# A change to a kernel

A Trainium2 kernel in raw Bass. Each change is traced through the code before it is run; then its result is given, and at the end why.

## The inputs

The reference program's inputs, by name, type and shape:

~~~text
x: float32 [64, 64, 128]
ctx_1024: float32 [64, 64, 128]
g_xattn: float32 [1]
g_ffn: float32 [1]
L0_ffn_shared_w1: float32 [512, 128]
L0_ffn_shared_w2: float32 [128, 512]
L0_ffn_experts_w1: float32 [8, 512, 128]
L0_ffn_experts_w2: float32 [8, 128, 512]
L0_ffn_gate_w: float32 [8, 128]
~~~

## The kernel

This version passes the check below. Parts that the changes do not touch are left out, as marked.

~~~python
import concourse.bass as bass
from concourse import mybir
from contextlib import ExitStack
def flamingo_gated_moe(nc, xP, ctxT, g_both, sw1T, sw2T, w1T, w2T, gateT, outP):
    f32 = mybir.dt.float32
    bf16 = mybir.dt.bfloat16
    i32 = mybir.dt.int32
    u32 = mybir.dt.uint32
    ALU = mybir.AluOpType
    ACT = mybir.ActivationFunctionType
    AX = mybir.AxisListType.X
    ds = bass.ds
    P = 128
    S = 64
    D = 128
    T = xP.shape[1]
    H = sw1T.shape[1]
    E = gateT.shape[1]
    K = 2
    TILES = T // P
    HC = H // P
    G = 4
    GROUPS = TILES // G
    GW = G * D
    EPS = 1e-5
    PARTS = 2
    GB = 4
    GC = 6
    STAGES = 3
    STAGE_TILES = (K * GB * G, (GROUPS - GB) * G, (GROUPS - GB) * G)
# ... lines 31 to 34 left out
    def whole_pairs(tiles):
        return -(-(tiles * P - E * (2 * P - 1)) // (2 * P))
# ... lines 37 to 40 left out
    GC_DONE = FIRST_DONE + (GC - GB) * G
# ... lines 42 to 46 left out
    ID, TOP, AT = D, D + 1, D + 1 + RANKED
# ... lines 48 to 53 left out
    X_SETS = 3
    T_AHEAD = 6
    COMBINE_AT = FIRST_DONE + 3
    UNITS = 2 * HC
# ... lines 58 to 63 stand in the diff
    set_from = {blocks[0]: s for s, blocks in enumerate(sets)}
    WEIGHTS = PAIRS + USED - FULL
    def weights_of(b):
        return b // 2 if b < FULL else b - PAIRS
# ... lines 68 to 74 left out
    def earlier(b, banks):
# ... lines 76 to 81 left out
    load_of = [next(i for i, (a, b) in enumerate(LOADS) if a <= g < b) for g in range(GROUPS)]
    stack = ExitStack()
    with stack:
# ... lines 85 to 88 left out
        x_dram = nc.dram_tensor("expert_rows", ((E + 1) * REGION, ROW), f32, kind="Internal").ap()
        y_dram = nc.dram_tensor("y_rows", (K * T + PADS * P, D), f32, kind="Internal").ap()
        y_by_token = [y_dram[k * T:(k + 1) * T, :].rearrange("(p c) d -> p (c d)", p=P) for k in range(K)]
        xres = sb("xres", [P, T])
        kT = sb("kT", [D, T])
        nT = sb("nT", [D, T])
        n = sb("n", [P, TILES, ROW])
        pad = sb("pad", [P, PADS, ROW])
        sw1 = sb("sw1", [D, H])
        sw2 = sb("sw2", [P, HC * D])
        w2 = sb("w2", [P, E * HC * D])
        w1_ring = sb("w1_ring", [D, W_RING, H])
        gT = sb("gT", [D, E])
# ... lines 102 to 104 left out
        before = sb("before", [P, P], bf16)
# ... lines 106 to 113 left out
        tanh_g = sb("tanh_g", [P, 2])
        stats = sb("stats", [P, 2, 2, G, 6])
        mv = sb("mv", [P, GROUPS + 3, 2, G, 2])
        var_eps = sb("var_eps", [P, GROUPS + 3, 2, G])
        rstd = sb("rstd", [P, GROUPS + 3, 2, G])
        shift = sb("shift", [P, GROUPS + 3, 2, G])
        neg_mean = sb("neg_mean", [P, GROUPS + 3, 2, G])
        half_bits = sb("half_bits", [P, 2, 2, G], i32)
        square = sb("square", [P, 2, 2, G])
        minus_half = sb("minus_half", [P, G])
# ... lines 124 to 127 left out
        scores = sb("scores", [P, 2, GW])
# ... lines 129 to 135 left out
        slot = sb("slot", [P, TILES, K], i32)
# ... lines 137 to 172 left out
        bank = [stack.enter_context(nc.psum_tensor(f"bank{i}", [P, 512], f32)) for i in range(8)]
        ps_s, ps_q, ps_n = bank[0], bank[1], bank[2]
# ... lines 175 to 177 left out
        ps_so, ps_sup = [bank[4], bank[7]] * (GROUPS // 2), [bank[5], bank[6]]
# ... lines 179 to 194 left out
        stats1_part = sem("stats1_part")
        stats1_done = sem("stats1_done")
        shift1_done = sem("shift1_done")
        q_done = sem("q_done")
        attn_psum = sem("attn_psum")
        x1_done = sem("x1_done")
        stats2_part = sem("stats2_part")
        stats2_done = sem("stats2_done")
        rstd2_done = sem("rstd2_done")
        shift2_done = sem("shift2_done")
        pairs_done = sem("pairs_done")
        n_done = sem("n_done")
# ... lines 207 to 238 left out
        y_loaded = [[sem(f"y_loaded{k}_{g}") for g in range(GROUPS)] for k in range(K)]
# ... lines 240 to 242 left out
        def at_least(eng, semaphore, value):
            if value > 0:
                eng.wait_ge(semaphore, value)
        def last_of(s):
            return sets[s][-1] + 1
        def stage_of(g, k):
            return 0 if g < GB else 1 + k
        def ps_up(b):
            return bank[bank_of(b, UP_BANKS)]
        def ps_y(b):
            return bank[bank_of(b, Y_BANKS)][:, 0:D]
        def group(g):
            return slice(g * GW, (g + 1) * GW)
        def tile(g, t):
# ... lines 257 to 262 stand in the diff
            return g + 2, 0
        def units_of(step):
            return range(UNTIL[step - 1] if step else 0, UNTIL[step])
        block = stack.enter_context(nc.Block())
        @block.sync
        def _(sp):
            for i, (a, b) in enumerate(LOADS):
                if i == 2:
                    sp.wait_ge(x_in[1], 16)
                sp.dma_start(xres[:, a * GW:b * GW], xP[:, a * GW:b * GW]).then_inc(x_in[i], 16)
                if i >= 2:
                    sp.dma_start(kT[:, a * GW:b * GW], ctxT[:, a * GW:b * GW]).then_inc(ctx_in[i], 16)
# ... lines 275 to 277 left out
            for half in range(2):
                cols = slice(half * E * H // 2, (half + 1) * E * H // 2)
                sp.dma_start(w2[:, cols], w2T[:, cols]).then_inc(w2_in, 16)
# ... lines 281 to 289 left out
            def load_w1(i):
# ... lines 291 to 296 left out
                at_least(sp, up_psum, last_with(first_of(i - W_RING)) + 1 if i >= W_RING else 0)
                sp.dma_start(w1_ring[:, slot_w], w1T[:, ds(at, H)]).then_inc(w1_in[slot_w], 16)
            def load_x(s):
                at_least(sp, xT_psum, s - X_SETS + 1)
# ... lines 301 to 309 left out
            def load_y(k, g):
                sp.dma_start(second_rows[g] if k else kT[:, group(g)], y_by_token[k][:, group(g)]).then_inc(y_loaded[k][g], 16)
            def store(g):
                sp.wait_ge(out_done, g + 1)
                sp.dma_start(outP[:, group(g)], xres[:, group(g)]).then_inc(stored, 16)
# ... lines 315 to 322 left out
            for b in range(USED):
# ... lines 324 to 342 left out
                if 0 <= b - COMBINE_AT - 6 < GB:
                    store(b - COMBINE_AT - 6)
                if b == GC_DONE + 3:
                    y_complete(GC_DONE)
                    for g in range(GB, GC):
                        load_y(1, g)
            for g in range(GB, GC):
                store(g)
            y_complete(USED)
            for g in range(GC, GROUPS):
                load_y(1, g)
            for g in range(GC, GROUPS):
                store(g)
            sp.wait_ge(stored, 16 * GROUPS)
        @block.gpsimd
        def _(pool):
            step = [0]
            def chained(instruction):
                step[0] += 1
                instruction.then_inc(pool_steps, 1)
                pool.wait_ge(pool_steps, step[0])
            chained(pool.memset(minus_half[:, :], -0.5))
# ... lines 365 to 370 left out
            chained(pool.memset(mask[:, :], 1.0))
            chained(pool.affine_select(out=mask[:, :], in_=mask[:, :], compare_op=ALU.is_ge, fill=0.0,
                                       base=0, pattern=[[1, P]], channel_multiplier=-1))
# ... lines 374 to 389 stand in the diff
                                           base=0, pattern=[[1, P]], channel_multiplier=-1))
                chained(pool.memset(ones[:, :], 1.0))
                chained(pool.affine_select(out=not_before[:, :], in_=ones[:, :], compare_op=ALU.is_ge, fill=0.0,
                                           base=0, pattern=[[-1, P]], channel_multiplier=1))
                chained(pool.iota(n[:, :, ID], pattern=[[1, TILES]], base=0, channel_multiplier=TILES,
                                  allow_small_or_imprecise_dtypes=True))
                chained(pool.iota(expert_row[:, :], pattern=[[1, E]], base=0, channel_multiplier=0,
                                  allow_small_or_imprecise_dtypes=True))
                chained(pool.iota(region_share[:, :, :, :], pattern=[[0, PARTS], [REGION // P, E], [0, G]], base=0,
                                  channel_multiplier=0, allow_small_or_imprecise_dtypes=True))
                for h in range(KINDS - 1):
                    chained(pool.iota(region_row[:, h * E:(h + 1) * E], pattern=[[REGION, E]], base=0,
                                      channel_multiplier=0, allow_small_or_imprecise_dtypes=True))
                pool.memset(unused[:, 1:2], 0.0).then_inc(consts_ready, 1)
            def block_constants():
                chained(pool.iota(block_start[:, :], pattern=[[P, USED]], base=0, channel_multiplier=0,
                                  allow_small_or_imprecise_dtypes=True))
                chained(pool.memset(ones_s[:, :], 1.0))
                chained(pool.memset(expert_step[:, :], 1.0))
                chained(pool.memset(expert_step[:, :].rearrange("p (i e) -> p i e", e=E)[:, :, E - 1], float(1 - E)))
                chained(pool.memset(expert_step[:, SEGMENTS - 1:], 0.0))
                chained(pool.memset(starts[:, SEGMENTS:], float(E * REGION)))
                chained(pool.memset(capped[:, 0:1], 0.0))
                chained(pool.memset(pad[:, :, :], 0.0))
                chained(pool.memset(pad[:, :, AT:AT + RANKED], -1.0))
                chained(pool.iota(pad[:, :, ID], pattern=[[P, PADS]], base=K * T, channel_multiplier=1,
                                  allow_small_or_imprecise_dtypes=True))
                pool.memset(unused[:, 0:1], 0.0).then_inc(consts_ready, 1)
            def scatter_x(g, t, k):
                i = g * G + t
                pool.indirect_dma_start(out=x_dram[:, :],
                                        out_offset=bass.IndirectOffsetOnAxis(ap=slot[:, i, k:k + 1], axis=0),
# ... lines 422 to 441 stand in the diff
                pool.wait_ge(y_done, b + 1)
                pool.indirect_dma_start(out=y_dram[:, :],
                                        out_offset=bass.IndirectOffsetOnAxis(ap=dest[:, b:b + 1], axis=0),
                                        in_=y[:, j], in_offset=None).then_inc(scattered[j], 16)
            for b in range(USED):
                scatter_y(b)
                if b == 0:
                    pool.wait_ge(slots_done, GROUPS + 1)
# ... lines 450 to 452 left out
                elif b < FULL and b % 2 == 1:
                    pause()
        @block.scalar
        def _(act):
            act.dma_start(kT[:, 0:GW], ctxT[:, 0:GW]).then_inc(ctx_in[0], 16)
            act.dma_start(kT[:, GW:2 * GW], ctxT[:, GW:2 * GW]).then_inc(ctx_in[1], 16)
            act.dma_start(tanh_g[:, :], g_both).then_inc(g_in, 16)
            act.dma_start(gT[:, :], gateT).then_inc(gT_in, 16)
# ... lines 461 to 483 stand in the diff
            def after_units(some):
                for u in some:
                    g, j = divmod(u, UNITS)
                    if j % 2 == 0 and in_range(g):
                        i = HC * g + j // 2
                        act.wait_ge(sup_psum, i + 1)
                        at_least(act, sdown_done, g - 1)
                        act.activation(sT[:, g % 2, j // 2], ps_sup[i % 2][:, :], ACT.Silu).then_inc(sT_done, 1)
                    if j == UNITS - 1 and in_range(g - 1):
# ... lines 493 to 525 stand in the diff
                act.activation(tanh_gap[:, cols], gap[:, cols], ACT.Tanh, scale=0.5).then_inc(gate_done, 1)
                act.wait_ge(gate_done, 2 * s + 1)
                act.activation(gate[:, cols], tanh_gap[:, cols], ACT.Identity, bias=half_g[:, :], scale=half_g[:, :])\
                    .then_inc(gate_done, 1)
            def silu(b):
                act.wait_ge(up_psum, b + 1)
                at_least(act, y_psum, last_with(b - H_SLOTS) + 1 if b >= H_SLOTS else 0)
                act.activation(hT[:, b % H_SLOTS], ps_up(b)[:, :], ACT.Silu).then_inc(hT_done, 1)
            def evacuate_y(b):
                act.wait_ge(y_psum, b + 1)
                at_least(act, scattered[b % Y_RING], 16 * (b // Y_RING))
                act.wait_ge(gate_done, 2 * (set_of[b] + 1))
                act.activation(y[:, b % Y_RING], ps_y(b), ACT.Copy, scale=gate[:, b:b + 1]).then_inc(y_done, 1)
            after_units(range(*LEAD[0]))
            after_units(range(*LEAD[1]))
            silu(0)
            after_units(range(*LEAD[2]))
            silu(1)
            after_units(range(*LEAD[3]))
            for b in range(USED):
                if b in set_from:
                    set_gates(set_from[b])
                after_units(units_before(b))
# ... lines 549 to 555 left out
        @block.vector
        def _(dve):
            step = [0]
            def chained(instruction):
# ... lines 560 to 580 stand in the diff
                chained(dve.tensor_scalar(var, mv[:, slots, kinds, :, 1], EPS, None, ALU.add))
                chained(dve.tensor_scalar(bits, var.bitcast(i32), 1, None, ALU.logical_shift_right))
                chained(dve.tensor_scalar(out.bitcast(i32), bits, -1.0, float(0x5f3759df), ALU.mult, ALU.add))
                for _ in range(3):
                    chained(dve.tensor_tensor(sq, out, out, ALU.mult))
                    chained(dve.scalar_tensor_tensor(out=sq, in0=sq, scalar=-0.5, in1=var, op0=ALU.mult, op1=ALU.mult))
                    chained(dve.scalar_tensor_tensor(out=out, in0=sq, scalar=1.5, in1=out, op0=ALU.add, op1=ALU.mult))
                return dve.scalar_tensor_tensor(out=shift[:, slots, kinds], in0=mv[:, slots, kinds, :, 0], scalar=-1.0,
                                                in1=out, op0=ALU.mult, op1=ALU.mult)
# ... lines 590 to 608 stand in the diff
            def choose(g):
                tiles = slice(g * G, (g + 1) * G)
                if g == 0:
                    dve.wait_ge(consts_ready, 2)
# ... lines 613 to 620 left out
                chained(dve.tensor_tensor(pick[:, g],
                                          n[:, tiles, AT:AT + K].bitcast(u32).unsqueeze(3).to_broadcast([P, G, K, E]),
                                          expert_row[:, :].unsqueeze(1).unsqueeze(1).to_broadcast([P, G, K, E]),
                                          ALU.is_equal))
                apart = E if g < GB else PARTS * E
                if g < GB:
                    chained(dve.tensor_tensor(to_add[:, 0:E, 1:].rearrange("p e t -> p t e"), pick[:, g, :, 0], pick[:, g, :, 1],
                                              ALU.add))
# ... lines 629 to 631 left out
                dve.tensor_tensor_scan(so_far[:, 0:apart].rearrange("p e t -> p (e t)"),
                                       restart[:, 0:apart].rearrange("p e t -> p (e t)"),
                                       to_add[:, 0:apart].rearrange("p e t -> p (e t)"), 0.0, ALU.mult, ALU.add)\
                    .then_inc(so_far_done, 1)
            def place(g):
                tiles = slice(g * G, (g + 1) * G)
                apart = E if g < GB else PARTS * E
                dve.wait_ge(pos_psum, g + 1)
                if g == GC - 1:
                    chained(dve.tensor_copy(count_gc[:, :], ps_gc))
                if g == GB - 1:
                    chained(dve.tensor_copy(count_early[:, :], ps_early))
                at = ps_pos[:, 0:apart * G].rearrange("p (e t) -> p t e", t=G)
                if g < GB:
                    dve.tensor_tensor(placed[:, :, :, :], pick[:, g], at.unsqueeze(2).to_broadcast([P, G, K, E]), ALU.mult)\
                        .then_inc(pos_read, 1)
                else:
                    dve.tensor_tensor(placed[:, :, :, :].rearrange("p t k e -> p t (k e)"),
                                      pick[:, g].rearrange("p t k e -> p t (k e)"), at, ALU.mult).then_inc(pos_read, 1)
                dve.wait_ge(pos_read, g + 1)
                if g < GB:
                    dve.tensor_reduce(slot[:, tiles, :], placed[:, :, :, :], AX, ALU.max).then_inc(slots_done, 1)
                else:
                    dve.tensor_reduce(slot[:, tiles, 0], placed[:, :, 0, :], AX, ALU.max).then_inc(slots_done, 1)
                    chained(dve.tensor_reduce(second_at[:, (g - GB) * G:(g - GB + 1) * G], placed[:, :, 1, :], AX, ALU.max))
# ... lines 657 to 660 left out
            def place_second():
# ... lines 662 to 664 left out
                dve.tensor_tensor(slot[:, GB * G:, 1], second_at[:, :], offset[:, :], ALU.add).then_inc(slots_done, 1)
# ... lines 666 to 669 left out
            def look_up(lo, hi, segments, moved):
# ... lines 671 to 686 left out
                dve.tensor_scalar(weight_at[:, lo:hi], expert_of[0:1, lo:hi], float(E - 1), float(H), ALU.min, ALU.mult)\
                    .then_inc(tables_done, 1)
            def tables_early():
                dve.wait_ge(consts_ready, 3)
                chained(dve.tensor_copy(rows_i[:, 0:E], count_early[:, :]))
                whole_blocks(slice(0, E), P_SHIFT + 1)
                chained(dve.tensor_scalar(gain[:, 0:E], rows[:, 0:E], -1.0, float(REGION), ALU.mult, ALU.add))
                chained(dve.tensor_tensor_scan(upto[:, 0:E], ones_s[:, 0:E], rows[:, 0:E], 0.0, ALU.mult, ALU.add))
                look_up(0, EARLY, E, None)
            def early_rows():
                chained(dve.tensor_scalar(capped[:, 1:], upto[:, 0:E], float(EARLY * P), None, ALU.min))
                chained(dve.tensor_tensor(taken[:, :], capped[:, 1:], capped[:, 0:E], ALU.subtract))
                chained(dve.tensor_scalar(base[:, :], taken[:, 0:1], -float(EARLY * P), None, ALU.add))
                chained(dve.tensor_tensor(starts[:, 0:E], region_row[:, 0:E], taken[:, :], ALU.add))
            def tables_full():
                chained(dve.tensor_copy(rows_i[:, 0:E], count[:, 0:E]))
                whole_blocks(slice(0, E), P_SHIFT + 1)
# ... lines 704 to 706 left out
                chained(dve.tensor_tensor_scan(upto[:, 0:E], ones_s[:, 0:E], length[:, 0:E], float(EARLY * P), ALU.mult, ALU.add))
                look_up(EARLY, FULL, E, base[0:1, :])
            def region_ends():
                first, total = slice(0, E), slice(2 * E, 3 * E)
                chained(dve.tensor_copy(until[:, first], count[:, 0:E]))
                chained(dve.tensor_tensor(until[:, E:2 * E], count[:, 0:E], count_gc[:, :], ALU.add))
                chained(dve.tensor_tensor(until[:, total], count[:, 0:E], count[:, E:], ALU.add))
                dve.tensor_tensor(end_row[:, :], until[0:1, total], region_row[0:1, 0:E], ALU.add).then_inc(end_row_done, 1)
            def tables_rest():
                chained(dve.tensor_scalar(rows_i[:, E:], until[:, :], float(P - 1), None, ALU.add))
                whole_blocks(slice(E, SEGMENTS), P_SHIFT)
                chained(dve.tensor_tensor(length[:, E:], rows[:, E:], rows[:, 0:SEGMENTS - E], ALU.subtract))
                chained(dve.tensor_tensor(starts[:, E:SEGMENTS], region_row[:, :], rows[:, 0:SEGMENTS - E], ALU.add))
                chained(dve.tensor_tensor(gain[:, :], starts[:, 1:], starts[:, 0:SEGMENTS], ALU.subtract))
                chained(dve.tensor_tensor(gain[:, :], gain[:, :], length[:, :], ALU.subtract))
                chained(dve.tensor_tensor_scan(upto[:, :], ones_s[:, :], length[:, :], float(EARLY * P), ALU.mult, ALU.add))
                look_up(FULL, USED, SEGMENTS, base[0:1, :])
            dve.memset(warm[:, :], 0.0).then_inc(warm_ready, 1)
# ... lines 725 to 747 stand in the diff
                    if in_range(s + 2):
                        residual(s + 2)
                    place(s)
                    for g in (s + 4, s + 5):
                        if in_range(g):
                            statistics1(g)
                else:
                    if in_range(s + 2):
                        residual(s + 2)
                    if in_range(s + 1):
                        norms(slice(s + 3, s + 5), slice(0, 2) if in_range(s + 3) else slice(0, 1)).then_inc(pairs_done, 1)
                    choose(s)
                    if in_range(s + 3):
                        mask_scores(s + 3)
                    place(s)
                    if s == GB - 1:
                        tables_early()
            def evacuate_xT(s):
                blocks = len(sets[s])
                dve.wait_ge(xT_psum, s + 1)
                at_least(dve, up_psum, last_of(s - X_SETS) if s >= X_SETS else 0)
                dve.tensor_copy(xT[:, s % X_SETS, 0:blocks * P], ps_x[:, 0:blocks * P]).then_inc(xT_done, 1)
                cols = slice(sets[s][0], last_of(s))
                ring = slice(s % X_SETS * SET, s % X_SETS * SET + blocks)
                chained(dve.tensor_tensor(is_second[:, cols], x_ring[:, ring, AT + 1].bitcast(u32), expert_of[:, cols], ALU.is_equal))
                chained(dve.tensor_tensor(margin[:, cols], x_ring[:, ring, TOP], x_ring[:, ring, TOP + 1], ALU.subtract))
                chained(dve.scalar_tensor_tensor(out=dest[:, cols], in0=is_second[:, cols], scalar=float(T),
                                                 in1=x_ring[:, ring, ID], op0=ALU.mult, op1=ALU.add))
                chained(dve.tensor_scalar(side[:, cols], is_second[:, cols], -2.0, 1.0, ALU.mult, ALU.add))
                dve.tensor_tensor(gap[:, cols], side[:, cols], margin[:, cols], ALU.mult).then_inc(gap_done, 1)
            def add_first(g):
                dve.wait_ge(y_loaded[0][g], 16)
                dve.tensor_tensor(xres[:, group(g)], xres[:, group(g)], kT[:, group(g)], ALU.add).then_inc(half_done, 1)
            def add_second(g):
                dve.wait_ge(half_done, g + 1 + (g == LAST))
                dve.wait_ge(y_loaded[1][g], 16)
                dve.tensor_tensor(xres[:, group(g)], xres[:, group(g)], second_rows[g], ALU.add).then_inc(out_done, 1)
            for b in range(-T_AHEAD, USED):
# ... lines 786 to 797 left out
                if COMBINE_AT + 3 <= b < COMBINE_AT + 3 + GB:
                    add_first(b - COMBINE_AT - 3)
                    add_second(b - COMBINE_AT - 3)
            def add_last_shared():
                dve.wait_ge(sdown_done, GROUPS)
                dve.wait_ge(half_done, GROUPS)
                dve.scalar_tensor_tensor(out=xres[:, group(LAST)], in0=ps_last_so[:, :], scalar=tanh_g[:, 1:2],
                                         in1=xres[:, group(LAST)], op0=ALU.mult, op1=ALU.add).then_inc(half_done, 1)
            for g in range(GB, GROUPS):
                add_first(g)
            for g in range(GB, LAST):
# ... lines 809 to 812 left out
        def _(pe):
            def score(g):
                pe.wait_ge(ctx_in[load_of[g]], 16)
                if g == 0:
                    pe.wait_ge(consts_ready, 1)
                at_least(pe, scores_done, g)
                pe.matmul(ps_s[:, :], ident4[:, 0], ident4[:, :, :].rearrange("p t d -> p (t d)"), start=True, stop=False,
                          skip_group_check=True)
                for t in range(G):
                    k_t = kT[:, tile(g, t)]
                    last = pe.matmul(ps_s[:, t * P:(t + 1) * P], k_t, k_t, start=False, stop=(t == G - 1),
                                     skip_group_check=True)
# ... lines 825 to 836 stand in the diff
                    pe.wait_ge(n_done, G * g + t + 1)
                    last = pe.transpose(ps_n[:, t * P:(t + 1) * P], n[:, g * G + t, 0:D], ident[:, :])
                last.then_inc(nT_psum, 1)
            def logits(g):
                if g == 0:
                    pe.wait_ge(gT_in, 16)
                pe.wait_ge(nT_done, g + 1)
                at_least(pe, pos_read, g)
                for t in range(G):
                    last = pe.matmul(ps_logit[:, t * E:(t + 1) * E], nT[:, tile(g, t)], gT[:, :], start=True, stop=True)
                last.then_inc(logit_psum, 1)
            def positions(g):
                if g == 0:
                    pe.wait_ge(consts_ready, 2)
                pe.wait_ge(so_far_done, g + 1)
                apart = E if g < GB else PARTS * E
                out = ps_pos[:, 0:apart * G].rearrange("p (e t) -> p e t", t=G)
                pe.matmul(out, before[:, :], so_far[:, 0:apart, 1:], start=True, stop=False)
                pe.matmul(out, not_before[:, :], so_far[:, 0:apart, 0:G], start=False, stop=False)
                share = region_share[:, :, :, :].rearrange("p a e t -> p (a e) t")[:, 0:apart]
                last = pe.matmul(out, ones[:, :], share, start=False, stop=True)
                if g == GB - 1:
                    last = pe.matmul(ps_early, ones[:, :], so_far[:, 0:E, G], start=True, stop=True)
                if g == GC - 1:
                    last = pe.matmul(ps_gc, ones[:, :], so_far[:, E:, G], start=True, stop=True)
                last.then_inc(pos_psum, 1)
            def counts():
                pe.wait_ge(pos_read, GROUPS)
                pe.matmul(ps_pos[:, 0:PARTS * E], ones[:, :], so_far[:, :, G], start=True, stop=True)\
                    .then_inc(count_psum, 1)
            def shared_units(some):
                for u in some:
                    g, j = divmod(u, UNITS)
                    if j % 2 == 0 and in_range(g):
                        i = HC * g + j // 2
                        if i == 0:
                            pe.wait_ge(sw_in, 32)
                        at_least(pe, sT_done, i - 1)
                        pe.matmul(ps_sup[i % 2][:, :], sw1[:, j // 2 * P:(j // 2 + 1) * P], nT[:, group(g)],
                                  start=True, stop=True).then_inc(sup_psum, 1)
                    if j % 2 == 1 and in_range(g - 1):
                        t = j // 2
                        cols = slice(t * P, (t + 1) * P)
                        pe.wait_ge(sT_done, HC * g)
                        at_least(pe, shared_out, g - 2)
                        for c in range(HC):
                            last = pe.matmul(ps_so[g - 1][:, cols], sT[:, (g - 1) % 2, c, cols], sw2[:, c * D:(c + 1) * D],
                                             start=(c == 0), stop=(c == HC - 1))
                        if t == G - 1:
                            last.then_inc(sdown_done, 1)
            def keep_warm(times):
                for _ in range(times):
                    pe.matmul(ps_so[0][:, :], warm[:, 0:P], warm[:, :], start=True, stop=True)
# ... lines 890 to 916 stand in the diff
                early = 7 if s % 2 == 1 and in_range(s + 2) else 3
                shared_units(rest[:early])
                positions(s)
                if s == GROUPS - 1:
                    shared_units(rest[early:early + 2])
                    counts()
                    shared_units(rest[early + 2:])
                else:
                    shared_units(rest[early:])
            def transpose_rows(s):
                if s == 0:
                    pe.wait_ge(scores_done, GROUPS)
                at_least(pe, xT_done, s)
                for i, b in enumerate(sets[s]):
                    j = s % X_SETS * SET + i
                    earlier = sum(1 for r in range(s % X_SETS, s, X_SETS) if len(sets[r]) > i)
                    pe.wait_ge(x_loaded[j], 16 * (earlier + 1))
                    last = pe.transpose(ps_x[:, i * P:(i + 1) * P], x_ring[:, j, 0:D], ident[:, :])
                last.then_inc(xT_psum, 1)
# ... lines 936 to 938 left out
            def up(b):
                s = set_of[b]
                w = weights_of(b)
                pe.wait_ge(xT_done, s + 1)
                pe.wait_ge(w1_in[w % W_RING], 16 * (w // W_RING + 1))
# ... lines 944 to 950 stand in the diff
                    pe.wait_ge(sT_done, HC * LAST)
                i = first_of(w) - sets[s][0]
                width = 2 * P if b < FULL else P
                for j in range(H // width):
                    c = (b % 2) * (HC // 2) + j if b < FULL else j
                    last = pe.matmul(ps_up(b)[:, j * width:(j + 1) * width],
                                     w1_ring[:, w % W_RING, c * P:(c + 1) * P],
                                     xT[:, s % X_SETS, i * P:i * P + width], start=True, stop=True)
                last.then_inc(up_psum, 1)
# ... lines 960 to 964 left out
            def down(b):
                at = pe.snap(weight_reg[b % 4], min_val=0, max_val=(E - 1) * H)
                pe.wait_ge(hT_done, last_with(b) + 1)
                if earlier(b, Y_BANKS) >= 0:
                    pe.wait_ge(y_done, earlier(b, Y_BANKS) + 1)
                elif bank_of(b, Y_BANKS) == 3:
                    pe.wait_ge(count_read, 1)
                elif bank_of(b, Y_BANKS) == 7:
# ... lines 973 to 975 left out
                for c in range(HC):
                    last = pe.matmul(ps_y(b), hidden(b, c), w2[:, ds(at + c * D, D)],
                                     start=(c == 0), stop=(c == HC - 1))
                last.then_inc(y_psum, 1)
# ... lines 980 to 984 left out
            shared_units(range(*LEAD[0]))
            transpose_rows(1)
            shared_units(range(*LEAD[1]))
# ... lines 988 to 1009 left out
            pe.wait_ge(sT_done, HC * GROUPS)
            for t in range(G):
                cols = slice(t * P, (t + 1) * P)
                for c in range(HC):
                    last = pe.matmul(ps_last_so[:, cols], sT[:, LAST % 2, c, cols], sw2[:, c * D:(c + 1) * D],
                                     start=(c == 0), stop=(c == HC - 1))
            last.then_inc(sdown_done, 1)
def kernel(**inputs):
# ... lines 1018 to 1020 left out
    P = 128
    x = np.asarray(inputs["x"])
    B, S, D = x.shape
    T = B * S
    w1, w2 = np.asarray(inputs["L0_ffn_experts_w1"]), np.asarray(inputs["L0_ffn_experts_w2"])
    sw1, sw2 = np.asarray(inputs["L0_ffn_shared_w1"]), np.asarray(inputs["L0_ffn_shared_w2"])
    E, H, _ = w1.shape
# ... lines 1028 to 1047 left out
~~~

## The check

Each version is built for the chip and then run in the instruction-level simulator with its race detector on. The run must end, and the outputs must be finite and agree with the reference within bounds. A version can fail by a data race, a semaphore race, a deadlock, NaN or inf, wrong values, a read of memory that it has not written, or a refusal by the build. The simulator fills memory that was never written with NaN and refuses most reads of bytes that still belong to an earlier tile.

## Change 1, to the kernel above

~~~diff
--- before.py
+++ after.py
@@ -58,6 +58,7 @@
     UNTIL = (7, 14, 20, 27, 33, 40, 46, 52)
     LEAD = ((52, 54), (54, 56), (57, 58), (59, 60))
     LAST = GROUPS - 1
+    POWERS1, POWERS2 = 6, 4
     sets = [range(max(0, a), min(USED, a + SET)) for a in range(FULL % SET - SET, USED, SET)]
     SETS = len(sets)
     set_of = {b: s for s, blocks in enumerate(sets) for b in blocks}
@@ -257,6 +258,10 @@
             return slice(g * GW + t * D, g * GW + (t + 1) * D)
         def in_range(g):
             return 0 <= g < GROUPS
+        def tiles_of(g, half):
+            return range(G) if half is None else range(half * G // 2, (half + 1) * G // 2)
+        def count_of(g, half=None):
+            return half + 1 if half is not None else g + 2 if g >= 0 else 0
         def first(g):
             return g, 1
         def second(g):
@@ -374,16 +379,18 @@
             chained(pool.affine_select(out=mask[:, S:P], in_=mask[:, S:P], compare_op=ALU.is_ge, fill=0.0,
                                        base=-S, pattern=[[0, P - S]], channel_multiplier=1))
             pool.memset(unused[:, 0:1], 0.0).then_inc(consts_ready, 1)
-            def norm(slot_kind, done):
+            def norm(slot_kind, tiles, done):
                 slot, kind = slot_kind
-                chained(pool.tensor_tensor(rstd[:, slot, kind], var_eps[:, slot, kind], minus_half[:, :], ALU.pow))
-                pool.tensor_tensor(shift[:, slot, kind], neg_mean[:, slot, kind], rstd[:, slot, kind], ALU.mult).then_inc(done, 1)
-            def norm1(g):
-                pool.wait_ge(stats1_done, g + 1)
-                norm(first(g), shift1_done)
-            def norm2(g):
-                pool.wait_ge(stats2_done, g + 1)
-                norm(second(g), shift2_done)
+                t = slice(tiles[0], tiles[-1] + 1)
+                chained(pool.tensor_tensor(rstd[:, slot, kind, t], var_eps[:, slot, kind, t], minus_half[:, t], ALU.pow))
+                pool.tensor_tensor(shift[:, slot, kind, t], neg_mean[:, slot, kind, t], rstd[:, slot, kind, t], ALU.mult)\
+                    .then_inc(done, 1)
+            def norm1(g, half=None):
+                pool.wait_ge(stats1_done, count_of(g, half))
+                norm(first(g), tiles_of(g, half), shift1_done)
+            def norm2(g, half=None):
+                pool.wait_ge(stats2_done, count_of(g, half))
+                norm(second(g), tiles_of(g, half), shift2_done)
             def routing_constants():
                 chained(pool.memset(before[:, :], 1.0))
                 chained(pool.affine_select(out=before[:, :], in_=before[:, :], compare_op=ALU.is_gt, fill=0.0,
@@ -422,20 +429,30 @@
                                         in_=n[:, i, :], in_offset=None).then_inc(x_scattered[stage_of(g, k)], 16)
             def pause():
                 chained(pool.memset(spacer[:, :], 0.0))
-            norm1(0)
+            norm1(0, 0)
+            norm1(0, 1)
+            routing_constants()
+            norm2(0, 0)
+            norm2(0, 1)
             norm1(1)
-            routing_constants()
-            norm2(0)
             norm1(2)
             norm2(1)
-            norm1(3)
-            block_constants()
             for g in range(GROUPS):
                 pool.wait_ge(slots_done, g + 1)
                 for i, (t, k) in enumerate([(t, k) for t in range(G) for k in range(K if g < GB else 1)]):
                     scatter_x(g, t, k)
-                    if i % 2 == 1 and g < GROUPS - 1:
+                    if (g, i) == (0, 0):
+                        norm2(2)
+                        norm1(3)
+                    if (g, i) == (0, 2):
+                        norm1(4)
+                    if (g, i) == (0, 4):
+                        norm2(3)
+                        norm1(5)
+                    if i % 2 == 1 and GB <= g < GROUPS - 1:
                         pause()
+                if g == 0:
+                    block_constants()
             later = [(g, t) for g in range(GB, GROUPS) for t in range(G)]
             def scatter_y(b):
                 j = b % Y_RING
@@ -461,23 +478,25 @@
             act.preload_act_table(ACT.Silu)
             def centre_and_scale(g):
                 slot, kind = first(g)
-                if g < GROUPS // 2:
-                    act.wait_ge(shift1_done, g + 1)
-                else:
-                    act.wait_ge(pairs_done, g // 2 - 1)
-                at_least(act, attn_psum, g - 1)
-                for t in range(G):
-                    act.activation(q[:, g % 2, t * D:(t + 1) * D], xres[:, tile(g, t)], ACT.Identity,
-                                   bias=shift[:, slot, kind, t:t + 1], scale=rstd[:, slot, kind, t:t + 1]).then_inc(q_done, 1)
+                if g >= POWERS1:
+                    act.wait_ge(pairs_done, 1)
+                at_least(act, attn_psum, count_of(g - 2))
+                for half in (0, 1) if g == 0 else (None,):
+                    if g < POWERS1:
+                        act.wait_ge(shift1_done, count_of(g, half))
+                    for t in tiles_of(g, half):
+                        act.activation(q[:, g % 2, t * D:(t + 1) * D], xres[:, tile(g, t)], ACT.Identity,
+                                       bias=shift[:, slot, kind, t:t + 1], scale=rstd[:, slot, kind, t:t + 1]).then_inc(q_done, 1)
             def normalise(g):
                 slot, kind = second(g)
-                if g < 2:
-                    act.wait_ge(shift2_done, g + 1)
-                else:
-                    act.wait_ge(pairs_done, g // 2)
-                for t in range(G):
-                    act.activation(n[:, g * G + t, 0:D], xres[:, tile(g, t)], ACT.Identity,
-                                   bias=shift[:, slot, kind, t:t + 1], scale=rstd[:, slot, kind, t:t + 1]).then_inc(n_done, 1)
+                if g >= POWERS2:
+                    act.wait_ge(pairs_done, g // 2 - 1)
+                for half in (0, 1) if g == 0 else (None,):
+                    if g < POWERS2:
+                        act.wait_ge(shift2_done, count_of(g, half))
+                    for t in tiles_of(g, half):
+                        act.activation(n[:, g * G + t, 0:D], xres[:, tile(g, t)], ACT.Identity,
+                                       bias=shift[:, slot, kind, t:t + 1], scale=rstd[:, slot, kind, t:t + 1]).then_inc(n_done, 1)
             def evacuate_nT(g):
                 act.wait_ge(nT_psum, g + 1)
                 act.activation(nT[:, group(g)], ps_n[:, :], ACT.Copy).then_inc(nT_done, 1)
@@ -493,33 +512,48 @@
                         act.wait_ge(sdown_done, g)
                         act.activation(shared[:, group(g - 1)], ps_so[g - 1][:, :], ACT.Copy, scale=tanh_g[:, 1:2])\
                             .then_inc(shared_out, 1)
-            centre_and_scale(0)
             act.wait_ge(g_in, 16)
             act.activation(tanh_g[:, :], tanh_g[:, :], ACT.Tanh).then_inc(tanh_done, 1)
             act.wait_ge(tanh_done, 1)
             act.activation(half_g[:, :], tanh_g[:, 1:2], ACT.Copy, scale=0.5).then_inc(tanh_done, 1)
             act.wait_ge(tanh_done, 2)
-            centre_and_scale(1)
+            centre_and_scale(0)
             normalise(0)
-            centre_and_scale(2)
             for s in range(GROUPS):
                 evacuate_nT(s)
                 some = units_of(s)
-                if s % 2 == 0:
-                    if s == 0:
-                        normalise(1)
+                if s == 0:
+                    centre_and_scale(1)
+                    after_units(some[:4])
+                    centre_and_scale(2)
+                    after_units(some[4:])
+                    normalise(1)
+                elif s == 1:
+                    after_units(some[:2])
+                    centre_and_scale(3)
+                    after_units(some[2:4])
+                    normalise(2)
+                    after_units(some[4:])
+                    centre_and_scale(4)
+                elif s == 2:
+                    after_units(some[:4])
+                    normalise(3)
+                    centre_and_scale(5)
+                    after_units(some[4:])
+                elif s % 2 == 0:
                     if in_range(s + 3):
                         centre_and_scale(s + 3)
                     after_units(some[:4])
-                    if s > 0 and in_range(s + 1):
+                    if in_range(s + 1):
                         normalise(s + 1)
+                    after_units(some[4:])
                 else:
                     after_units(some[:4])
                     if in_range(s + 1):
                         normalise(s + 1)
                     if in_range(s + 3):
                         centre_and_scale(s + 3)
-                after_units(some[4:])
+                    after_units(some[4:])
             def set_gates(s):
                 act.wait_ge(gap_done, s + 1)
                 cols = slice(sets[s][0], last_of(s))
@@ -560,21 +594,33 @@
                 step[0] += 1
                 instruction.then_inc(route, 1)
                 dve.wait_ge(route, step[0])
-            def mean_variance(g, slot_kind, which, part_done):
+            def raw_statistics(g, half, which, part_done):
+                for t in tiles_of(g, half):
+                    dve.bn_stats(stats[:, which, g % 2, t, :], xres[:, tile(g, t)]).then_inc(part_done, 1)
+            def aggregate(g, half, slot_kind, which, part_done):
                 slot, kind = slot_kind
-                for t in range(G):
-                    dve.bn_stats(stats[:, which, g % 2, t, :], xres[:, tile(g, t)]).then_inc(part_done, 1)
-                dve.wait_ge(part_done, G * (2 * g + 1))
-                for t in range(G):
+                tiles = tiles_of(g, half)
+                earlier = 2 * (G * g + tiles[0])
+                dve.wait_ge(part_done, earlier + len(tiles))
+                for t in tiles:
                     dve.bn_aggr(mv[:, slot, kind, t, :], stats[:, which, g % 2, t, :]).then_inc(part_done, 1)
-                dve.wait_ge(part_done, G * (2 * g + 2))
-            def for_power(slot_kind):
+                dve.wait_ge(part_done, earlier + 2 * len(tiles))
+            def for_power(g, half, slot_kind):
                 slot, kind = slot_kind
-                dve.tensor_scalar(neg_mean[:, slot, kind], mv[:, slot, kind, :, 0], -1.0, None, ALU.mult)
-                return dve.tensor_scalar(var_eps[:, slot, kind], mv[:, slot, kind, :, 1], EPS, None, ALU.add)
-            def statistics1(g):
+                tiles = tiles_of(g, half)
+                t = slice(tiles[0], tiles[-1] + 1)
+                dve.tensor_scalar(neg_mean[:, slot, kind, t], mv[:, slot, kind, t, 0], -1.0, None, ALU.mult)
+                return dve.tensor_scalar(var_eps[:, slot, kind, t], mv[:, slot, kind, t, 1], EPS, None, ALU.add)
+            def raw_statistics1(g, half=None):
                 dve.wait_ge(x_in[load_of[g]], 16)
-                mean_variance(g, first(g), 0, stats1_part)
+                raw_statistics(g, half, 0, stats1_part)
+            def end_statistics1(g, half=None):
+                aggregate(g, half, first(g), 0, stats1_part)
+                if g < POWERS1:
+                    for_power(g, half, first(g)).then_inc(stats1_done, 1)
+            def statistics1(g, half=None):
+                raw_statistics1(g, half)
+                end_statistics1(g, half)
             def norms(slots, kinds):
                 out, var = rstd[:, slots, kinds], var_eps[:, slots, kinds]
                 bits, sq = half_bits[:, :, kinds], square[:, :, kinds]
@@ -590,19 +636,25 @@
             def mask_scores(g):
                 if g == 0:
                     dve.wait_ge(consts_ready, 1)
-                at_least(dve, attn_psum, g - 1)
+                at_least(dve, attn_psum, count_of(g - 2))
                 dve.wait_ge(s_psum, g + 1)
                 dve.tensor_tensor(scores[:, g % 2].rearrange("p (t d) -> p t d", d=P),
                                   ps_s[:, :].rearrange("p (t d) -> p t d", d=P),
                                   mask[:, :].unsqueeze(1).to_broadcast([P, G, P]), ALU.mult).then_inc(scores_done, 1)
-            def residual(g):
+            def residual(g, half=None):
                 if g == 0:
                     dve.wait_ge(tanh_done, 1)
-                dve.wait_ge(attn_psum, g + 1)
-                dve.scalar_tensor_tensor(out=xres[:, group(g)], in0=ps_q[:, :], scalar=tanh_g[:, 0:1],
-                                         in1=xres[:, group(g)], op0=ALU.mult, op1=ALU.add).then_inc(x1_done, 1)
-                dve.wait_ge(x1_done, g + 1)
-                mean_variance(g, second(g), 1, stats2_part)
+                tiles = tiles_of(g, half)
+                here = slice(tiles[0] * D, (tiles[-1] + 1) * D)
+                cols = slice(g * GW + here.start, g * GW + here.stop)
+                dve.wait_ge(attn_psum, count_of(g, half))
+                dve.scalar_tensor_tensor(out=xres[:, cols], in0=ps_q[:, here], scalar=tanh_g[:, 0:1],
+                                         in1=xres[:, cols], op0=ALU.mult, op1=ALU.add).then_inc(x1_done, 1)
+                dve.wait_ge(x1_done, count_of(g, half))
+                raw_statistics(g, half, 1, stats2_part)
+                aggregate(g, half, second(g), 1, stats2_part)
+                if g < POWERS2:
+                    for_power(g, half, second(g)).then_inc(stats2_done, 1)
             def add_shared(g):
                 dve.wait_ge(shared_out, g + 1)
                 dve.tensor_tensor(xres[:, group(g)], xres[:, group(g)], shared[:, group(g)], ALU.add).then_inc(shared_done, 1)
@@ -725,23 +777,32 @@
             chained(dve.memset(restart[:, :, :], 1.0))
             chained(dve.memset(restart[:, :, 0:1], 0.0))
             chained(dve.memset(so_far[:, :, G:], 0.0))
-            statistics1(0)
-            for_power(first(0)).then_inc(stats1_done, 1)
-            statistics1(1)
-            for_power(first(1)).then_inc(stats1_done, 1)
+            statistics1(0, 0)
+            statistics1(0, 1)
             mask_scores(0)
+            raw_statistics1(1)
+            residual(0, 0)
+            residual(0, 1)
+            end_statistics1(1)
             mask_scores(1)
-            residual(0)
-            for_power(second(0)).then_inc(stats2_done, 1)
             statistics1(2)
-            for_power(first(2)).then_inc(stats1_done, 1)
-            residual(1)
-            for_power(second(1)).then_inc(stats2_done, 1)
             mask_scores(2)
-            statistics1(3)
-            for_power(first(3)).then_inc(stats1_done, 1)
             for s in range(GROUPS):
-                if s % 2 == 0:
+                if s == 0:
+                    choose(0)
+                    residual(1)
+                    place(0)
+                    mask_scores(3)
+                    residual(2)
+                    statistics1(3)
+                elif s == 1:
+                    choose(1)
+                    statistics1(4)
+                    place(1)
+                    mask_scores(4)
+                    residual(3)
+                    statistics1(5)
+                elif s % 2 == 0:
                     choose(s)
                     if in_range(s + 3):
                         mask_scores(s + 3)
@@ -825,12 +886,13 @@
                 last.then_inc(s_psum, 1)
             def apply_scores(g):
                 pe.wait_ge(scores_done, g + 1)
-                at_least(pe, x1_done, g)
-                for t in range(G):
-                    pe.wait_ge(q_done, G * g + t + 1)
-                    cols = slice(t * P, (t + 1) * P)
-                    last = pe.matmul(ps_q[:, cols], scores[:, g % 2, cols], q[:, g % 2, cols], start=True, stop=True)
-                last.then_inc(attn_psum, 1)
+                at_least(pe, x1_done, count_of(g - 1))
+                for half in (0, 1) if g == 0 else (None,):
+                    for t in tiles_of(g, half):
+                        pe.wait_ge(q_done, G * g + t + 1)
+                        cols = slice(t * P, (t + 1) * P)
+                        last = pe.matmul(ps_q[:, cols], scores[:, g % 2, cols], q[:, g % 2, cols], start=True, stop=True)
+                    last.then_inc(attn_psum, 1)
             def transpose_n(g):
                 at_least(pe, nT_done, g)
                 for t in range(G):
@@ -890,27 +952,39 @@
             pe.wait_ge(warm_ready, 1)
             keep_warm(8)
             score(0)
-            keep_warm(8)
+            keep_warm(6)
+            apply_scores(0)
             score(1)
-            apply_scores(0)
-            keep_warm(3)
+            keep_warm(4)
+            transpose_n(0)
+            score(2)
+            logits(0)
+            some = units_of(0)
+            shared_units(some[:2])
             apply_scores(1)
-            score(2)
-            keep_warm(5)
-            for s in range(GROUPS):
+            shared_units(some[2:4])
+            positions(0)
+            shared_units(some[4:])
+            score(3)
+            apply_scores(2)
+            some = units_of(1)
+            transpose_n(1)
+            logits(1)
+            shared_units(some[:4])
+            apply_scores(3)
+            score(4)
+            positions(1)
+            shared_units(some[4:])
+            for s in range(2, GROUPS):
                 some = units_of(s)
                 if s % 2 == 1 and in_range(s + 2):
                     apply_scores(s + 2)
                 transpose_n(s)
-                if s == 0:
-                    keep_warm(4)
-                elif in_range(s + 3):
+                if in_range(s + 3):
                     score(s + 3)
                 else:
                     shared_units(some[:1])
                 logits(s)
-                if s == 0:
-                    score(3)
                 rest = some if in_range(s + 3) else some[1:]
                 if s % 2 == 0 and in_range(s + 2):
                     apply_scores(s + 2)
@@ -944,7 +1018,7 @@
                 if earlier(b, UP_BANKS) >= 0:
                     pe.wait_ge(hT_done, earlier(b, UP_BANKS) + 1)
                 elif bank_of(b, UP_BANKS) == 1:
-                    pe.wait_ge(x1_done, GROUPS)
+                    pe.wait_ge(x1_done, GROUPS + 1)
                 elif bank_of(b, UP_BANKS) == 2:
                     pe.wait_ge(nT_done, GROUPS)
                 else:
~~~

### Trace

1. The diff, hunk by hunk.
   - Constants `POWERS1, POWERS2 = 6, 4`; helpers `tiles_of` and `count_of`.
   - Pool: `norm` works on a tile slice of `rstd`, `shift`, `var_eps`, `neg_mean`; its calls are reordered around `routing_constants`, the scatters and `block_constants`.
   - ACT: `centre_and_scale` and `normalise` split group 0 into halves and change the `shift*_done`/`pairs_done` thresholds; the main order changes.
   - DVE: statistics are split into raw, aggregate and power parts; `residual` takes a half; `attn_psum`, `x1_done` and `stats*_part` counts change; a new schedule covers s = 0 and 1.
   - PE: `apply_scores` increments `attn_psum` twice for group 0, the order is new, and the bank 1 reuse wait becomes `GROUPS + 1`.

2. Helpers. `UNTIL` has 8 entries, so GROUPS = 8. `tiles_of(0, 0)` = 0,1 and `tiles_of(0, 1)` = 2,3. `count_of(0,0)` = 1, `(0,1)` = 2, `count_of(1)` = 3, `count_of(7)` = 9, and a negative g gives 0, which `at_least` skips.

3. `stats1_part`. Half 0 adds two `bn_stats` (2), waits 2, adds two `bn_aggr` (4), waits 4. Half 1 has `earlier` = 2·2 = 4, waits 6, then 8. Group 1 has `earlier` = 8, waits 12, then 16. Between `raw_statistics1(1)` and `end_statistics1(1)` the residual touches `stats2_part` and `stats[:, 1]` only, so the interleaving mixes no counts. Group 7 has `earlier` = 56 and ends at 64. The counts are exact.

4. `stats1_done` gets 7 increments (two halves, groups 1 to 5), and `norm1(5)` waits for 7. `stats2_done` gets 5, and `norm2(3)` waits for 5. ACT waits `shift1_done` up to 7 and `shift2_done` up to 5, matching Pool's calls. `for_power` puts the increment on the second of two Vector operations; the Trainium skill's Vector engine page says an unwaited next operation normally does not start until the pipe empties, and ScalarE/VectorE queues are strict FIFO, so `neg_mean` is behind the same signal.

5. Does the removed s = 1 `norms` leave a slot unnormalised? At s = 3 it covers slots 6,7 with both kinds: first(6), first(7), second(4), second(5). Their `mv` comes from `statistics1(6)`, `statistics1(7)` and `residual(4)` at s = 2 and `residual(5)` just before. At s = 5 it covers slots 8,9 kind 0: second(6), second(7). ACT waits 1 for `centre_and_scale(6/7)` and `normalise(4/5)`, and 2 for `normalise(6/7)`. Slots 0 to 5 of kind 1 and 2 to 5 of kind 0 come from Pool. Every slot has one writer.

6. Deadlock, start. PE `score(0)` and `apply_scores(0)` need `mask_scores(0)` and ACT's q halves. DVE then runs both residual halves, `end_statistics1(1)` and `mask_scores(1)`. `mask_scores(2)` needs `score(2)`, which stands behind `transpose_n(0)`; that needs `normalise(0)`, then Pool's `norm2(0, *)`, fed by the residual halves already issued. `residual(1)` waits `attn_psum` 3. PE reaches `apply_scores(1)` after unit 0 of `shared_units`, and ACT's `centre_and_scale(1)` needs `norm1(1)` with `stats1_done` 3, already given. No cycle.

7. Deadlock, Pool inside the scatters. After `slots_done` 1, `norm2(2)` needs `residual(2)`, whose `apply_scores(2)` needs `q_done` 12 and `x1_done` 3, both independent of later Pool work. `norm1(3)` needs `statistics1(3)`. `norm1(4)` needs DVE past `choose(1)`, which needs `logits(1)` with `pos_read` 1 from `place(0)`. `norm2(3)` needs `residual(3)`, then `apply_scores(3)`, whose units need `sT_done` 4. ACT gives that in `after_units(some[4:])` at s = 0. `norm1(5)` needs `statistics1(5)`, and ACT's `centre_and_scale(4)` has Pool's `norm1(4)`, which is earlier. It drains.

8. Middle trip, s = 3. PE `apply_scores(5)` waits `x1_done` 6 from `residual(4)` and `q_done` 24. DVE `residual(5)` waits `attn_psum` 7, then `norms`. ACT `normalise(4)` waits `pairs_done` 1. `tables_early` waits `consts_ready` 3, and `block_constants` follows group 0's scatters. No cycle. At the last group `residual(7)` waits `attn_psum` 9, and `x1_done` ends at 9, as the new `GROUPS + 1` demands.

9. Buffer reuse of `q` and `scores`: group 2 waits `count_of(0)` = 2, meaning both halves of group 0. Group 3 waits 3. Correct. `xres` of half 0 is rewritten only after `attn_psum` 1, which lies behind ACT's reads of tiles 0,1 through `q_done`.

10. Bank of `ps_q`. `ps_s, ps_q, ps_n = bank[0], bank[1], bank[2]`, and each is `[P, 512]` f32, exactly one 2 KiB bank. In `apply_scores(0)` half 0 writes columns 0:256 and gives `attn_psum` 1. PE then goes to tiles 2 and 3, held only by `pe.wait_ge(q_done, 3)` and 4. `at_least(pe, x1_done, count_of(g - 1))` has value 0 here and stands outside the half loop.
   DVE's `residual(0, 0)` waits `attn_psum` 1 and reads `ps_q[:, 0:256]`. Does anything order this read with PE's writes of columns 256:512?

11. `q_done` 3 comes from ACT after `shift1_done` 2, from Pool's `norm1(0, 1)`, from DVE's `statistics1(0, 1)`. All of that precedes `residual(0, 0)` in DVE order and none of it waits for the residual. In the other direction the residual waits only for the first half. The PE write and the DVE read are unordered.
   The bytes are disjoint, but bank and all four quadrants are the same. The PSUM page of the Trainium skill says different engines touching one bank × quadrant collide even at disjoint columns, and that the guard must be by bank. The old code gave one `attn_psum` increment after all four tiles, so DVE's read followed every write.

12. Does other printed code keep this rule? `logits(g)` waits `pos_read` g before writing `ps_logit`, `apply_scores(g)` for g ≥ 1 waits the whole preceding residual, and `score` waits `scores_done`. The second half of group 0 is the place where a bank is shared between a running writer and a reader. `residual(0, 1)` waits `attn_psum` 2 and is safe.

13. Remaining: `start=True` of tile 2 clears only has_written bits, so half 0's data stays. The sliced Pool operands are SBUF `[P, 2]` or `[P, 4]` and legal. Users of the changed counts in left-out lines cannot be checked.

14. Weighing. Counts, slots and order of waits close. The one finding is the unordered PE write and Vector read of bank 1 in group 0, met early. It is reported if the detector treats a bank as the unit of conflict; by bytes alone there would be no overlap and the version would pass. The forecast is a race on `ps_q`, with that doubt left open.

Verdict before the run: it fails with a data race (chance of passing: 35 in 100).

### Result

The version failed with a data race.

~~~text
PsumBankConflict: PSUM bank conflict (core 0): DVE READ(bank1) and the earlier PE WRITE(bank1) both use PSUM bank 1, partitions 0-31, and nothing orders them: the earlier instruction is PE instruction #23 and engine DVE is only synchronized with PE instructions through #21.
Prior Instruction I-3475 :  PE Matmult wait:S[q_done]>=4 out=[dt.float32@bank1_set+384:[[512, 128], [1, 128]]] in=[dt.float32@q_set+384:[[1024, 128], [1, 128]], dt.float32@scores_set+384:[[1024, 128], [1, 128]]] start_tensor_calc=True stop_tensor_calc=True tile_size=(128, 128) tile_position=(0, 0)  update:S[attn_psum]++1
Current Instruction I-2614 : DVE TensorScalarPtr wait:S[attn_psum]>=1 out=[dt.float32@xres_set:[[4096, 128], [1, 256]]] in=[dt.float32@bank1_set:[[512, 128], [1, 256]], dt.float32@tanh_g_set:[[2, 128], [1, 1]], dt.float32@xres_set:[[4096, 128], [1, 256]]] op0=AluOpType.mult reverse0=False op1=AluOpType.add reverse1=False apply_transpose=False is_tensor_scalar_addr=False is_scalar_tensor_tensor=True is_tensor_tensor_scan=False negate_second_output=False  update:S[x1_done]++1
~~~

## Trying a fix

Steps 10 and 11 found it: PE #23 writes tile 3 at `bank1_set+384`, while `residual(0, 0)` waits only for `attn_psum` 1, hence #21. The second half must wait for `x1_done` 1, after that read; delaying `residual(0, 0)` instead would give up its early start.

~~~diff
--- before.py
+++ after.py
@@ -887,6 +887,6 @@
             def apply_scores(g):
                 pe.wait_ge(scores_done, g + 1)
-                at_least(pe, x1_done, count_of(g - 1))
                 for half in (0, 1) if g == 0 else (None,):
+                    at_least(pe, x1_done, half or count_of(g - 1))
                     for t in tiles_of(g, half):
                         pe.wait_ge(q_done, G * g + t + 1)
~~~

The threshold is 0 for half 0, 1 for half 1 and `count_of(g - 1)` for later groups, so every write to `ps_q` follows the previous read. `residual(0, 0)` needs only `attn_psum` 1, `tanh_done` 1 and earlier statistics, none behind PE's second half, so the new wait closes no cycle. No counts change. The doubt is a later fault hidden by this early stop, above all in left-out waits on the changed semaphores. Chance of passing: 80 in 100.

The patched version passed the check.

The run confirms that the pair on `ps_q` is ordered and that no other fault stops this check; the patched version was not run on a chip. The patch cures the fault. It gives up the overlap of tiles 2 and 3 with half 0's residual. The forecast's "needs only `attn_psum` 1, `tanh_done` 1 and earlier statistics" leaves out `mask_scores(0)`, which also stands before it and waits for `consts_ready` 1 and `s_psum` 1. `attn_psum` 1 already implies that operation, because `apply_scores(0)` waits for `scores_done` 1, so the conclusion stands.

## Why change 1 failed

The PSUM page of the Trainium skill gives the rule: two engines on one bank × quadrant must be ordered, even at disjoint columns. A chip run is exposed to harm whenever they overlap: error 1004 and wrong read data. Before the change, the single `attn_psum` increment of group 0 came after all four tiles, and `residual` waited for it, so no write of the group was left to meet the read.

The trace in hindsight. The forecast was right. Steps 10 and 11 decided it: they found the pair, with no wait in either direction. Step 6 is wrong to say that `score(0)` needs `mask_scores(0)` and the q halves: only `apply_scores(0)` does, and `mask_scores(0)` itself waits for `s_psum` 1 from `score(0)`; its finding of no cycle is not affected. Step 4's placing of `neg_mean` behind the next operation's increment is an inference from the drain text, which itself warns that the gap is no data-visibility fence; neither the message nor the passing run settles that for a chip. The doubt in step 14, bank or bytes as the unit, is settled: the checker goes by bank and partitions, and disjoint columns do not help. The 35 was too high for a pair on which every ordering line was printed. The patched version passed with that one order added.

To carry over. When one PSUM-producing loop is split so that a reader starts after the first part, check whether the later parts write the same bank and quadrants. If so, disjoint columns do not order them: each later write needs to be ordered after the read, or the read after that write, for example by a wait, or the later parts need another bank or other quadrants.
